# A change to a kernel

A Trainium2 kernel in Tile for eight cores. Each change is traced through the code before it is run; then its result is given, and at the end why.

## The inputs

From the reference program:

~~~python
kernel_name = 'mk_prb_d1_jaxref_r4_2d5e0e'
~~~

The reference program's inputs, by name, type and shape, before any split over the cores:

~~~text
L0_attn_x: bfloat16 [2, 2048, 512]
L0_attn_Wq: bfloat16 [16, 32, 32]
L0_attn_Wdkv: bfloat16 [16, 128, 32]
L0_attn_Wuk: bfloat16 [16, 128, 32]
L0_attn_Wuv: bfloat16 [16, 128, 32]
L0_attn_ln_g: bfloat16 [16, 128]
L0_attn_ln_b: bfloat16 [16, 128]
L0_attn_Wo_h: bfloat16 [16, 32, 32]
L0_attn_Wo: bfloat16 [512, 512]
L0_attn_bo: bfloat16 [512]
L0_ffn_gate_w: bfloat16 [512, 8]
L0_ffn_gate_b: bfloat16 [8]
L0_ffn_expert_w: bfloat16 [8, 512, 512]
L0_ffn_expert_b: bfloat16 [8, 512]
~~~

## The kernel

This version passes the check below.

~~~python
import math
import concourse.bass as bass
from concourse import mybir
F32 = mybir.dt.float32
BF = mybir.dt.bfloat16
AF = mybir.ActivationFunctionType
ALU = mybir.AluOpType
AX = mybir.AxisListType
ET = mybir.EngineType
RG = [list(range(8))]
EPS = 1e-5
NB = 15
I32 = mybir.dt.uint32
def input_shard_spec():
    hd = ("core_a", "core_b")
    return {
        "L0_attn_x": ("hbm", None, None),
        "L0_attn_Wq": (hd, None, None),
        "L0_attn_Wdkv": (hd, None, None),
        "L0_attn_Wuk": (hd, None, None),
        "L0_attn_Wuv": (hd, None, None),
        "L0_attn_ln_g": (hd, None),
        "L0_attn_ln_b": (hd, None),
        "L0_attn_Wo_h": (hd, None, None),
    }
def kernel(tc, ins, outs):
    from contextlib import ExitStack
    with ExitStack() as ctx:
        _body(ctx, tc, ins, outs)
def _body(ctx, tc, ins, outs):
    nc = tc.nc
    x = ins["L0_attn_x"]
    out = outs[0]
    const = ctx.enter_context(tc.sbuf_pool(name="const", bufs=1))
    work = ctx.enter_context(tc.sbuf_pool(name="work", bufs=3))
    pp = ctx.enter_context(tc.sbuf_pool(name="pp", bufs=8))
    ps_sc = ctx.enter_context(tc.psum_pool(name="ps_sc", bufs=3))
    ps_acc = ctx.enter_context(tc.psum_pool(name="ps_acc", bufs=1))
    ps_f = ctx.enter_context(tc.psum_pool(name="ps_f", bufs=1))
    xb = [const.tile([128, 4, 512], BF, name=f"xb{c}") for c in range(4)]
    def load_xb(c, eng=None, n0=0, n1=4):
        (eng or nc.sync).dma_start(
            out=xb[c][:, n0:n1, :],
            in_=x[0, 512 * c + 128 * n0 : 512 * c + 128 * n1, :].rearrange("(n p) d -> p n d", p=128),
        )
    def wload(name, pat, shape, eng=None):
        t = const.tile(shape, BF, name=name)
        (eng or nc.sync).dma_start(out=t[:], in_=pat)
        return t
    load_xb(0, nc.sync, 0, 2)
    pid = nc.partition_id()
    bsel = pid % 2
    gsel = pid // 2
    xo_all = const.tile([128, 4, 512], BF, name="xo_all")
    nc.scalar.dma_start(
        out=xo_all[:].rearrange("p c (o d) -> p c o d", o=1),
        in_=x[0, :, :].rearrange("(c g p) d -> p c g d", c=4, p=128)[:, :, bass.ds(gsel, 1), :],
    )
    nc.scalar.preload_act_table_set("natural_log_exp_and_others")
    wd = wload("wd", ins["L0_attn_Wdkv"][:, :, :].rearrange("h l d -> l h d"), [128, 4, 32])
    g4 = wload("g4", ins["L0_attn_ln_g"][:, :], [4, 128])
    load_xb(0, nc.sync, 2, 4)
    wuk = wload("wuk", ins["L0_attn_Wuk"][:, :, :].rearrange("h l d -> l h d"), [128, 4, 32])
    wq = wload("wq", ins["L0_attn_Wq"][:, :, :].rearrange("h i j -> (h i) j"), [128, 32])
    wuv = wload("wuv", ins["L0_attn_Wuv"][:, :, :].rearrange("h l d -> l h d"), [128, 4, 32])
    woh = wload("woh", ins["L0_attn_Wo_h"][:, :, :].rearrange("h i j -> (h i) j"), [128, 32])
    b4 = wload("b4", ins["L0_attn_ln_b"][:, :], [4, 128])
    load_xb(1)
    bo = wload("bo", ins["L0_attn_bo"][:].partition_broadcast(128), [128, 512])
    gw = wload("gw", ins["L0_ffn_gate_w"][:, :].rearrange("(k p) e -> p k e", p=128), [128, 4, 8])
    gb = wload("gb", ins["L0_ffn_gate_b"][:].partition_broadcast(128), [128, 8])
    ew = ins["L0_ffn_expert_w"]
    eb_in = ins["L0_ffn_expert_b"]
    wo = wload("wo", ins["L0_attn_Wo"][:, :].rearrange("(n p) f -> p n f", p=128), [128, 4, 512])
    wst = ctx.enter_context(tc.sbuf_pool(name="wst", bufs=4))
    dram = ctx.enter_context(tc.tile_pool(name="dram", bufs=1, space=bass.MemoryType.DRAM))
    XN = dram.tile([512, 512], BF, name="XN")
    Y = dram.tile([128 * NB, 512], BF, name="Y")
    def bulk_loads():
        gate = const.tile([128, 24], F32, name="bulk_gate")
        nc.sync.dma_start(out=gate[:], in_=mr[:].rearrange("p n k -> p (n k)"))
        load_xb(2)
        load_xb(3)
    ctx.enter_context(tc.manual_schedule(engines={ET.PE, ET.Activation, ET.DVE, ET.Pool, ET.SP}))
    ident = const.tile([128, 128], BF, name="ident")
    nc.gpsimd.memset(ident[:], 0.0)
    nc.gpsimd.affine_select(
        out=ident[:], in_=ident[:], compare_op=ALU.not_equal, fill=1.0, base=0,
        pattern=[[-1, 128]], channel_multiplier=1,
    )
    epst = const.tile([128, 1], F32, name="epst")
    nc.vector.memset(epst[:], EPS)
    bm = const.tile([128, 128], BF, name="bm")
    nc.vector.memset(bm[:], 0.0)
    bm4 = const.tile([128, 4], BF, name="bm4")
    nc.vector.memset(bm4[:], 0.0)
    for h in range(4):
        nc.vector.memset(bm[32 * h : 32 * h + 32, 32 * h : 32 * h + 32], 1.0)
        nc.vector.memset(bm4[32 * h : 32 * h + 32, h : h + 1], 1.0)
    ones = const.tile([128, 128], BF, name="ones")
    nc.vector.memset(ones[:], 1.0)
    cen = const.tile([128, 128], BF, name="cen")
    nc.vector.tensor_scalar(cen[:], ident[:], 1.0, -1.0 / 128, ALU.mult, ALU.add)
    rev8 = const.tile([128, 8], F32, name="rev8")
    thr = const.tile([128, 4], F32, name="thr")
    blkid = const.tile([128, NB], F32, name="blkid")
    io128 = const.tile([128, 128], F32, name="io128")
    pcol = const.tile([128, 1], F32, name="pcol")
    ccol = const.tile([128, 8], F32, name="ccol")
    lowe = const.tile([128, 8, 8], F32, name="lowe")
    tri = const.tile([128, 128], BF, name="tri")
    def routing_consts():
        def io(t, pattern, base=0, cm=0):
            nc.gpsimd.iota(t, pattern, base=base, channel_multiplier=cm, allow_small_or_imprecise_dtypes=True)
        io(rev8[:], [[-1, 8]], base=8)
        io(thr[:], [[128, 4]])
        io(blkid[:], [[1, NB]])
        io(io128[:], [[1, 128]])
        io(pcol[:], [[0, 1]], cm=1)
        io(ccol[:].rearrange("p (k c) -> p k c", k=2), [[0, 2], [1, 4]])
        io(lowe[:], [[1, 8], [-1, 8]])
        nc.gpsimd.tensor_scalar(lowe[:], lowe[:], 0.0, None, ALU.is_gt)
        nc.gpsimd.affine_select(
            out=tri[:], in_=ones[:], compare_op=ALU.is_gt, fill=0.0, base=0, pattern=[[1, 128]],
            channel_multiplier=-1,
        )
    xnT = const.tile([128, 2048], BF, name="xnT")
    kT = const.tile([128, 2048], BF, name="kT")
    qT = const.tile([128, 2048], BF, name="qT")
    V = const.tile([128, 16, 4, 33], BF, name="V")
    mv = const.tile([128, 4, 2], F32, name="mv")
    rr = const.tile([128, 4], F32, name="rr")
    rl = const.tile([128, 4], F32, name="rl")
    mvo = const.tile([128, 3, 2], F32, name="mvo")
    rlo = const.tile([128, 3], F32, name="rlo")
    mro = const.tile([128, 3, 2], F32, name="mro")
    mo4 = const.tile([128, 4, 2], F32, name="mo4")
    mre = const.tile([128, 8, 6], F32, name="mre")
    mr = const.tile([128, 12, 2], F32, name="mr")
    xn = const.tile([128, 16, 128], BF, name="xn")
    kk = const.tile([128, 16, 4, 32], BF, name="kk")
    pr = const.tile([128, 2048], BF, name="pr")
    snd = [const.tile([128, 8, 128], BF, name=f"snd{e}") for e in range(4)]
    rcv = [const.tile([128, 8, 128], BF, name=f"rcv{e}") for e in range(4)]
    res = [const.tile([128, 512], BF, name=f"res{e}") for e in range(4)]
    evp = ctx.enter_context(tc.sbuf_pool(name="evp", bufs=2))
    evr = {}
    def scratch():
        return ps_sc.tile([128, 2, 512], F32, name="sc", tag="sc")
    def sF():
        return ps_f.tile([128, 512], F32, name="ft", tag="ft")[:]
    def sA():
        return ps_acc.tile([128, 512], F32, name="acc", tag="acc")[:]
    def sS():
        return scratch()[:, 0, :]
    def st_stats(n):
        st = work.tile([128, 6], F32, name="st")
        nc.vector.bn_stats(st[:], xb[n // 4][:, n % 4, :])
        nc.vector.bn_aggr(mv[:, n, :], st[:])
    def st_rsq(n0, n1):
        nc.scalar.activation(rl[:, n0:n1], mv[:, n0:n1, 1], AF.Ln, bias=epst[:])
        nc.scalar.activation(rr[:, n0:n1], rl[:, n0:n1], AF.Exp, scale=-0.5)
    def so_stats(c):
        st = work.tile([128, 6], F32, name="st")
        nc.vector.bn_stats(st[:], xo_all[:, c, :])
        nc.vector.bn_aggr(mvo[:, c - 1, :], st[:])
    def so_rsq():
        nc.vector.tensor_copy(mro[:, :, 0], mvo[:, :, 0])
        nc.scalar.activation(rlo[:], mvo[:, :, 1], AF.Ln, bias=epst[:])
        nc.scalar.activation(mro[:, :, 1], rlo[:], AF.Exp, scale=-0.5)
    def so_gather():
        with tc.collective(replica_groups=RG, shared_outs=[mre[:]], sems=1) as cc:
            (sem,) = cc.sems
            inc = cc.remote_dma_broadcast_einops(
                mre[:], mro[:].rearrange("p c k -> p (c k)"), remote_sem=sem, repeat="R p f -> S p R f"
            )
            cc.wait_inc(sem, inc, acquire=[mre[:]])
    def so_pick():
        nc.vector.tensor_copy(
            mr[:].rearrange("p (c g) k -> p g c k", c=3),
            mre[:].rearrange("p (g b) (c k) -> p g b c k", b=2, c=3)[:, :, bass.ds(bsel, 1), :, :].rearrange(
                "p g b c k -> p g (b c) k"
            ),
        )
    def st_xn(n0, n1, eng=None):
        for n in range(n0, n1):
            m_, r_ = (mv[:, n, 0:1], rr[:, n : n + 1]) if n < 4 else (mr[:, n - 4, 0:1], mr[:, n - 4, 1:2])
            (eng or nc.vector).tensor_scalar(
                xn[:, n, :], xb[n // 4][:, n % 4, bass.ds(gsel * 128, 128)], m_, r_,
                ALU.subtract, ALU.mult,
            )
    def st_B(n0, n1, bank, cp=None):
        t = bank.bitcast(BF)
        for n in range(n0, n1):
            nc.tensor.transpose(t[:, 128 * (n - n0) : 128 * (n - n0) + 128], xn[:, n, :], ident[:])
        return lambda: (cp or nc.vector.tensor_copy)(xnT[:, 128 * n0 : 128 * n1], t[:, 0 : 128 * (n1 - n0)])
    def st_C1(n0, n1, bank):
        cs = slice(128 * n0, 128 * n1)
        t = bank[:, 0 : 128 * (n1 - n0)]
        nc.tensor.matmul(t, Gb[:], xnT[:, cs], start=True, stop=True)
        return lambda: nc.vector.tensor_tensor(pr[:, cs], t, xnT[:, cs], ALU.mult)
    def st_C2(n0, n1, bank, cp=None):
        cs = slice(128 * n0, 128 * n1)
        t = bank[:, 0 : 128 * (n1 - n0)]
        nc.tensor.matmul(t, Qb[:], xnT[:, cs], start=True, stop=True)
        return lambda: (cp or nc.vector.tensor_copy)(qT[:, cs], t)
    vcs = {}
    def st_D(n0, n1, bank):
        m = 4 * (n1 - n0)
        for n in range(n0, n1):
            nc.tensor.matmul(
                bank[:, 4 * (n - n0) : 4 * (n - n0) + 4], pr[:, 128 * n : 128 * n + 128], bm4[:],
                start=True, stop=True,
            )
        def post():
            vc = work.tile([128, 16], F32, name="vc")
            nc.vector.tensor_scalar(vc[:, 0:m], bank[:, 0:m], 0.0, EPS, ALU.max, ALU.add)
            vcs[n0] = vc
        return post
    rks = {}
    def st_rk(n0, n1):
        m = 4 * (n1 - n0)
        vl = work.tile([128, 16], F32, name="vl")
        rk = work.tile([128, 16], F32, name="rk")
        nc.scalar.activation(vl[:, 0:m], vcs[n0][:, 0:m], AF.Ln)
        nc.scalar.activation(rk[:, 0:m], vl[:, 0:m], AF.Exp, scale=-0.5)
        rks[n0] = rk
    def st_kk(n0, n1, eng):
        m = 4 * (n1 - n0)
        eng.tensor_tensor(
            kk[:, n0:n1, :, :].rearrange("p n h d -> p (n h) d"),
            xn[:, n0:n1, :].rearrange("p n (h d) -> p (n h) d", h=4),
            rks[n0][:, 0:m].unsqueeze(2).broadcast_to([128, m, 32]), ALU.mult,
        )
    def st_E(n0, n1, bank, cp=None):
        t = bank.bitcast(BF)
        for n in range(n0, n1):
            nc.tensor.transpose(
                t[:, 128 * (n - n0) : 128 * (n - n0) + 128],
                kk[:, n, :, :].rearrange("p h d -> p (h d)"), ident[:],
            )
        return lambda: (cp or nc.vector.tensor_copy)(kT[:, 128 * n0 : 128 * n1], t[:, 0 : 128 * (n1 - n0)])
    def st_F(n0, n1, bank, cp=None):
        m = n1 - n0
        for n in range(n0, n1):
            nc.tensor.matmul(
                bank[:, 128 * (n - n0) : 128 * (n - n0) + 128], kT[:, 128 * n : 128 * n + 128], Nb[:],
                start=True, stop=True,
            )
        return lambda: (cp or nc.vector.tensor_copy)(
            V[:, n0:n1, :, 0:32], bank[:, 0 : 128 * m].rearrange("p (n h e) -> p n h e", n=m, h=4)
        )
    def scores(u, j, sa, sb):
        for i in range(2):
            kt = 2 * j + i
            q0 = 256 * u + (128 if (j == u and i == 1) else 0)
            n = 256 * (u + 1) - q0
            for h in range(4):
                hs = slice(32 * h, 32 * h + 32)
                nc.tensor.matmul(
                    (sa, sb)[h // 2][:, h % 2, 256 * i : 256 * i + n],
                    kT[hs, 128 * kt : 128 * kt + 128], qT[hs, q0 : q0 + n],
                    start=True, stop=True, tile_position=(32 * h, 0),
                )
    def exps(u, j, sa, sb, mid=None):
        W = 512 if j < u else 384
        P = []
        for s_ in (sa, sb):
            if mid and s_ is sb:
                mid()
            t = pp.tile([128, 2, 512], BF, name="P", tag="P")
            nc.scalar.activation(t[:, :, 0:W], s_[:, :, 0:W], AF.Exp)
            P.append(t)
        if j == u:
            for t in P:
                v = t[:].rearrange("p h (i c) -> p h i c", i=2)[:, :, :, 0:128]
                nc.gpsimd.affine_select(
                    out=v, in_=v, pattern=[[0, 2], [0, 2], [1, 128]], compare_op=ALU.is_ge, fill=0.0,
                    base=0, channel_multiplier=-1,
                )
        return P
    groups = [(u, j) for u in range(8) for j in [u] + list(range(u))]
    G = len(groups)
    SA = {}
    SB = {}
    P = {}
    fbase = const.tile([128, 4, 512], F32, name="fbase")
    xnr = const.tile([128, 4, 512], BF, name="xnr")
    xoT = const.tile([128, 4, 512], BF, name="xoT")
    S8 = const.tile([128, 8], F32, name="S8")
    lg = const.tile([128, 4, 8], F32, name="lg")
    oh = const.tile([128, 2, 4, 8], F32, name="oh")
    Mb = const.tile([128, 4, 8], BF, name="Mb")
    Mc = const.tile([128, 5, 8], BF, name="Mc")
    slot = const.tile([128, 8], F32, name="slot")
    slot_i = const.tile([128, 8], I32, name="slot_i")
    tok_i = const.tile([128, NB], I32, name="tok_i")
    eb_i = const.tile([128, NB], mybir.dt.int32, name="eb_i")
    rh = const.tile([128, 8, 2, NB], BF, name="rh")
    ohl = const.tile([128, 8, 128], BF, name="ohl")
    def own_stats():
        nc.vector.tensor_copy(mo4[:, 0, 0:1], mv[:, :, 0][:, bass.ds(gsel, 1)])
        nc.vector.tensor_copy(mo4[:, 0, 1:2], rr[:, bass.ds(gsel, 1)])
        nc.vector.tensor_copy(mo4[:, 1:4, :], mro[:])
    def own_base(c):
        nc.gpsimd.tensor_tensor(fbase[:, c, :], xo_all[:, c, :], bo[:], ALU.add)
    def own_norm(c):
        nc.vector.tensor_scalar(
            xnr[:, c, :], xo_all[:, c, :], mo4[:, c, 0:1], mo4[:, c, 1:2], ALU.subtract, ALU.mult
        )
    def own_store():
        nc.sync.dma_start(out=XN[:, :].rearrange("(c p) d -> p c d", p=128), in_=xnr[:])
    def own_T(c, bank, cp=None):
        t = bank.bitcast(BF)
        for k in range(4):
            nc.tensor.transpose(t[:, 128 * k : 128 * k + 128], xo_all[:, c, 128 * k : 128 * k + 128], ident[:])
        return lambda: (cp or nc.vector.tensor_copy)(xoT[:, c, :], t[:, 0:512])
    def gate_mm(bank):
        for k in range(4):
            nc.tensor.matmul(bank[:, 32:40], ones[:], gw[:, k, :], start=(k == 0), stop=(k == 3))
        for c in range(4):
            for k in range(4):
                nc.tensor.matmul(
                    bank[:, 8 * c : 8 * c + 8], xoT[:, c, 128 * k : 128 * k + 128], gw[:, k, :],
                    start=(k == 0), stop=(k == 3),
                )
        def post():
            tt = nc.vector.tensor_tensor
            mu = mo4[:, :, 0:1].broadcast_to([128, 4, 8])
            nc.vector.tensor_copy(S8[:], bank[:, 32:40])
            t0 = work.tile([128, 4, 8], F32, name="rt0")
            tt(t0[:], S8[:].unsqueeze(1).broadcast_to([128, 4, 8]), mu, ALU.mult)
            tt(lg[:], bank[:, 0:32].rearrange("p (c e) -> p c e", c=4), t0[:], ALU.subtract)
        return post
    def bcl(ap, n):
        return ap.unsqueeze(2).broadcast_to([ap.shape[0], ap.shape[1], n])
    rev_b = rev8[:].unsqueeze(1).broadcast_to([128, 4, 8])
    def route_top(k):
        tt = nc.vector.tensor_tensor
        if k == 0:
            tt(lg[:], lg[:], mo4[:, :, 1:2].broadcast_to([128, 4, 8]), ALU.mult)
            tt(lg[:], lg[:], gb[:].unsqueeze(1).broadcast_to([128, 4, 8]), ALU.add)
        else:
            nc.vector.scalar_tensor_tensor(lg[:], oh[:, 0], -1e30, lg[:], ALU.mult, ALU.add)
        m = work.tile([128, 4], F32, name="rm")
        nc.vector.reduce_max(m[:], lg[:], axis=AX.X)
        q = work.tile([128, 4, 8], F32, name="rq")
        tt(q[:], lg[:], bcl(m[:], 8), ALU.is_equal)
        tt(q[:], q[:], rev_b, ALU.mult)
        i_ = work.tile([128, 4], F32, name="ri")
        nc.vector.reduce_max(i_[:], q[:], axis=AX.X)
        tt(oh[:, k], rev_b, bcl(i_[:], 8), ALU.is_equal)
        if k == 1:
            tt(Mb[:], oh[:, 0], oh[:, 1], ALU.add)
            nc.vector.memset(Mc[:, 0, :], 0.0)
            for c in range(4):
                tt(Mc[:, c + 1, :], Mc[:, c, :], Mb[:, c, :], ALU.add)
    def rank_mm(bank):
        R = bank[:, 0:32]
        nc.tensor.matmul(R, tri[:], Mb[:].rearrange("p c e -> p (c e)"), start=True, stop=False)
        nc.tensor.matmul(R, ones[:], Mc[:, 0:4, :].rearrange("p c e -> p (c e)"), start=False, stop=True)
        nc.tensor.matmul(bank[:, 32:40], ones[:], Mc[:, 4, :], start=True, stop=True)
        def post():
            tt = nc.vector.tensor_tensor
            q = work.tile([128, 8, 4], F32, name="rc")
            tt(q[:], bcl(bank[:, 32:40], 4), thr[:].unsqueeze(1).broadcast_to([128, 8, 4]), ALU.is_gt)
            nb = work.tile([128, 8], F32, name="rnb")
            nc.vector.reduce_sum(nb[:], q[:], axis=AX.X)
            up = work.tile([128, 8, 8], F32, name="rup")
            tt(up[:], lowe[:], nb[:].unsqueeze(1).broadcast_to([128, 8, 8]), ALU.mult)
            cx = work.tile([128, 8], F32, name="rcx")
            nc.vector.reduce_sum(cx[:], up[:], axis=AX.X)
            sf = work.tile([128, 4, 8], F32, name="rsf")
            nc.vector.scalar_tensor_tensor(
                sf[:], cx[:].unsqueeze(1).broadcast_to([128, 4, 8]), 128.0, R.rearrange("p (c e) -> p c e", c=4),
                ALU.mult, ALU.add,
            )
            for k in range(2):
                t = work.tile([128, 4, 8], F32, name="rst")
                tt(t[:], oh[:, k], sf[:], ALU.mult)
                nc.vector.reduce_sum(slot[:, 4 * k : 4 * k + 4], t[:], axis=AX.X)
            tt(nb[:], nb[:], cx[:], ALU.add)
            eq = work.tile([128, NB, 8], F32, name="req")
            tt(eq[:], bcl(blkid[:], 8), nb[:].unsqueeze(1).broadcast_to([128, NB, 8]), ALU.is_ge)
            ebf = work.tile([128, NB], F32, name="rebf")
            nc.vector.reduce_sum(ebf[:], eq[:], axis=AX.X)
            nc.vector.tensor_scalar(eb_i[:], ebf[:], 7.0, None, ALU.min)
            nc.vector.tensor_copy(slot_i[:], slot[:])
        return post
    def route_inv():
        tt = nc.vector.tensor_tensor
        hi_i = work.tile([128, 8], I32, name="rhi")
        nc.vector.tensor_scalar(hi_i[:], slot_i[:], 7, None, ALU.logical_shift_right)
        hi = work.tile([128, 8], F32, name="rhf")
        nc.vector.tensor_copy(hi[:], hi_i[:])
        lo = work.tile([128, 8], F32, name="rlo_")
        nc.vector.scalar_tensor_tensor(lo[:], hi[:], -128.0, slot[:], ALU.mult, ALU.add)
        tt(ohl[:], bcl(lo[:], 128), io128[:].unsqueeze(1).broadcast_to([128, 8, 128]), ALU.is_equal)
        oq = work.tile([128, 8, NB], F32, name="roq")
        tt(oq[:], bcl(hi[:], NB), blkid[:].unsqueeze(1).broadcast_to([128, 8, NB]), ALU.is_equal)
        nc.vector.tensor_scalar(rh[:, :, 0, :], oq[:], pcol[:], None, ALU.mult)
        tt(rh[:, :, 1, :], oq[:], bcl(ccol[:], NB), ALU.mult)
    def inv_mm(bank):
        for k in range(8):
            nc.tensor.matmul(
                bank[:, 0 : 2 * NB], ohl[:, k, :], rh[:, k, :, :].rearrange("p a b -> p (a b)"),
                start=(k == 0), stop=(k == 7),
            )
        def post():
            t1 = work.tile([128, NB], F32, name="rt1")
            nc.vector.tensor_copy(t1[:], bank[:, 0:NB])
            nc.vector.scalar_tensor_tensor(tok_i[:], bank[:, NB : 2 * NB], 128.0, t1[:], ALU.mult, ALU.add)
        return post
    we, be, xg, xgT, ft = {}, {}, {}, {}, {}
    def blk_load(i):
        e_ = nc.sync.value_load(eb_i[0:1, i : i + 1], min_val=0, max_val=7)
        we[i] = wst.tile([128, 4, 512], BF, name="we", tag="we")
        nc.sync.dma_start(
            out=we[i][:].rearrange("p (x k) o -> p x k o", x=1),
            in_=ew[bass.ds(e_, 1), :, :].rearrange("e (k p) o -> p e k o", p=128),
        )
        be[i] = wst.tile([128, 512], BF, name="be", tag="be")
        nc.sync.dma_start(
            out=be[i][:], in_=eb_in[bass.ds(e_, 1), :].rearrange("e o -> (e o)").partition_broadcast(128)
        )
    def blk_gather(i):
        xg[i] = wst.tile([128, 512], BF, name="xg", tag="xg")
        nc.gpsimd.indirect_dma_start(
            xg[i][:], None, XN[:, :], bass.IndirectOffsetOnAxis(ap=tok_i[:, i : i + 1], axis=0)
        )
    def blk_T(i, bank):
        t = bank.bitcast(BF)
        for k in range(4):
            nc.tensor.transpose(t[:, 128 * k : 128 * k + 128], xg[i][:, 128 * k : 128 * k + 128], ident[:])
        xgT[i] = wst.tile([128, 512], BF, name="xgT", tag="xgT")
        return lambda: nc.vector.tensor_copy(xgT[i][:], t[:, 0:512])
    def blk_mm(i):
        ft[i] = sF()
        for k in range(4):
            nc.tensor.matmul(
                ft[i], xgT[i][:, 128 * k : 128 * k + 128], we[i][:, k, :], start=(k == 0), stop=(k == 3)
            )
    def blk_post(i):
        z = work.tile([128, 512], BF, name="z")
        nc.vector.tensor_tensor(z[:], ft.pop(i), be[i][:], ALU.add)
        y = work.tile([128, 512], BF, name="y")
        nc.vector.tensor_scalar(y[:], z[:], 0.0, None, ALU.max)
        nc.sync.dma_start(out=Y[128 * i : 128 * i + 128, :], in_=y[:])
    yg = const.tile([128, 8, 512], BF, name="yg")
    def comb_gather(c):
        for k in range(2):
            nc.gpsimd.indirect_dma_start(
                yg[:, 4 * k + c, :], None, Y[:, :], bass.IndirectOffsetOnAxis(ap=slot_i[:, 4 * k + c : 4 * k + c + 1], axis=0)
            )
    def comb_add(c):
        t = work.tile([128, 512], F32, name="ysum")
        nc.vector.tensor_tensor(t[:], yg[:, c, :], yg[:, 4 + c, :], ALU.add)
        nc.vector.scalar_tensor_tensor(fbase[:, c, :], t[:], 0.5, fbase[:, c, :], ALU.mult, ALU.add)
    woT = const.tile([128, 4, 512], BF, name="woT")
    def prep_wo(k, bank):
        t = bank.bitcast(BF)
        for n in range(4):
            nc.tensor.transpose(t[:, 128 * n : 128 * n + 128], wo[:, n, 128 * k : 128 * k + 128], ident[:])
        return lambda: nc.vector.tensor_copy(woT[:, k, :], t[:, 0:512])
    def pv(u, j, P_, acc, first):
        for i in range(2):
            kt = 2 * j + i
            for h in range(4):
                for qb in range(2):
                    if j == u and i == 1:
                        if qb == 0:
                            continue
                        c0 = 256
                    else:
                        c0 = 256 * i + 128 * qb
                    nc.tensor.matmul(
                        acc[:, qb, h, :], P_[h // 2][:, h % 2, c0 : c0 + 128], V[:, kt, h, :],
                        start=(first and i == 0 and h == 0 and qb == 0), stop=(j == u - 1 or u == 0),
                        skip_group_check=True,
                    )
    fo = {}
    def finish_dve(u, acc):
        rd = work.tile([128, 8], F32, name="rd")
        av = acc.rearrange("p b h e -> p (b h) e")
        nc.vector.reciprocal(rd[:], av[:, :, 32])
        o = work.tile([128, 8, 32], BF, name="o")
        nc.vector.tensor_tensor(
            o[:], av[:, :, 0:32], rd[:].unsqueeze(2).broadcast_to([128, 8, 32]), ALU.mult
        )
        fo[u] = o
    def finish_T(u, bank):
        t = bank.bitcast(BF)
        of = fo[u][:].rearrange("p (b h) e -> p b (h e)", b=2)
        for b in range(2):
            nc.tensor.transpose(t[:, 128 * b : 128 * b + 128], of[:, b, :], ident[:])
        h = 2 * (u % 2)
        return lambda: nc.vector.tensor_scalar(
            snd[u // 2][:].rearrange("p (g b) q -> p g b q", b=2)[:, h : h + 2, bass.ds(bsel, 1), :],
            t[:, 0:256].rearrange("p (g b q) -> p g b q", g=2, b=1),
            cvT[:], None, ALU.add,
        )
    def exchange(e):
        with tc.collective(replica_groups=RG, shared_outs=[rcv[e][:]], sems=1) as cc:
            (sem,) = cc.sems
            inc = cc.remote_dma_broadcast_einops(
                rcv[e][:], snd[e][:].rearrange("p s q -> p (s q)"), remote_sem=sem,
                rearrange="R p (S q) -> S p R q",
            )
            cc.wait_inc(sem, inc, acquire=[rcv[e][:]])
    def outproj(e, bank):
        rv = rcv[e][:].rearrange("p (g b) q -> p g b q", b=2)
        for g in range(4):
            nc.tensor.matmul(
                bank, rv[:, g, bass.ds(bsel, 1), :].rearrange("p b q -> p (b q)"), woT[:, g, :],
                start=(g == 0), stop=(g == 3),
            )
        return lambda: nc.vector.tensor_tensor(res[e][:], bank, fbase[:, e, :], ALU.add)
    def gather(e):
        evr[e] = evp.tile([128, 8, 512], BF, name="evr", tag="evr")
        with tc.collective(replica_groups=RG, shared_outs=[evr[e][:]], sems=1) as cc:
            (sem,) = cc.sems
            inc = cc.remote_dma_broadcast_einops(
                evr[e][:], res[e][:], remote_sem=sem, repeat="R p f -> S p R f"
            )
            cc.wait_inc(sem, inc, acquire=[evr[e][:]])
        for b in range(2):
            nc.sync.dma_start(
                out=out[b, 512 * e : 512 * e + 512, :].rearrange("(g q) d -> q g d", q=128),
                in_=evr[e][:].rearrange("p (g b) d -> p g b d", b=2)[:, :, b, :],
            )
    nc.gpsimd.memset(V[:, :, :, 32:33], 1.0)
    for e in range(4):
        nc.gpsimd.memset(snd[e][:], 0.0)
    st_stats(0)
    st_stats(1)
    st_rsq(0, 2)
    p = sF()
    nc.tensor.matmul(p[:, 0:128], cen[:], wd[:].rearrange("p h d -> p (h d)"), start=True, stop=True)
    wc = const.tile([128, 128], BF, name="wc")
    nc.scalar.copy(wc[:], p[:, 0:128])
    p2 = sA()
    nc.tensor.matmul(p2[:, 0:4], g4[:], ident[0:4, 0:4], start=True, stop=True)
    gbT = const.tile([128, 8], BF, name="gbT")
    nc.scalar.copy(gbT[:, 0:4], p2[:, 0:4])
    st_xn(0, 2)
    def masked(bank, lhsT, rhs, name, scale=1.0):
        nc.tensor.matmul(bank[:, 0:128], lhsT, rhs, start=True, stop=True)
        t = const.tile([128, 128], BF, name=name)
        nc.vector.scalar_tensor_tensor(t[:], bank[:, 0:128], scale, bm[:], ALU.mult, ALU.mult)
        return t
    def blk(src, name):
        t = const.tile([128, 4, 32], BF, name=name)
        nc.gpsimd.tensor_tensor(
            t[:], src[:].unsqueeze(1).broadcast_to([128, 4, 32]),
            bm[:].rearrange("p (h d) -> p h d", h=4), ALU.mult,
        )
        return t[:].rearrange("p h d -> p (h d)")
    def transp(bank, src, name):
        qb = bank.bitcast(BF)
        nc.tensor.transpose(qb[:, 0:128], src, ident[:])
        t = const.tile([128, 128], BF, name=name)
        nc.scalar.copy(t[:], qb[:, 0:128])
        return t
    wq_b = blk(wq, "wq_b")
    woh_b = blk(woh, "woh_b")
    Gb = masked(sS(), wc[:], wc[:], "Gb", 1.0 / 128)
    b = st_B(0, 2, sS(), nc.scalar.copy)
    wcg = const.tile([128, 4, 32], BF, name="wcg")
    nc.vector.tensor_tensor(
        wcg[:], wc[:].rearrange("p (h d) -> p h d", h=4),
        gbT[:, 0:4].unsqueeze(2).broadcast_to([128, 4, 32]), ALU.mult,
    )
    wcgf = wcg[:].rearrange("p h d -> p (h d)")
    b()
    st_stats(2)
    wqT = transp(sS(), wq_b, "wqT")
    T1 = masked(sA(), wuk[:].rearrange("p h d -> p (h d)"), wcgf, "T1")
    b = st_C1(0, 2, sF())
    b()
    st_stats(3)
    q = sS()
    nc.tensor.matmul(q[:, 0:128], wqT[:], T1[:], start=True, stop=True)
    Qb = const.tile([128, 128], BF, name="Qb")
    nc.scalar.mul(Qb[:], q[:, 0:128], 1.0 / math.sqrt(128.0))
    b = st_D(0, 2, sS())
    b()
    st_rk(0, 2)
    b = st_C2(0, 2, sS(), nc.scalar.copy)
    b()
    st_rsq(2, 4)
    so_stats(1)
    st_kk(0, 2, nc.vector)
    b = st_E(0, 2, sF())
    st_xn(2, 4)
    b()
    so_stats(2)
    SA[0] = scratch()
    SB[0] = scratch()
    scores(*groups[0], SA[0], SB[0])
    so_stats(3)
    def mid0():
        so_rsq()
        so_gather()
    P[0] = exps(*groups[0], SA[0], SB[0], mid0)
    b = st_B(2, 4, sA())
    b()
    T2 = masked(sF(), wuv[:].rearrange("p h d -> p (h d)"), wcgf, "T2")
    b = st_C1(2, 4, sS())
    b()
    b = st_C2(2, 4, sA())
    b()
    b = st_D(2, 4, sF())
    b()
    st_rk(2, 4)
    wohT = transp(sS(), woh_b, "wohT")
    own_stats()
    st_kk(2, 4, nc.vector)
    b = st_E(2, 4, sA())
    b()
    so_pick()
    bulk_loads()
    st_xn(4, 8)
    q = sF()
    nc.tensor.matmul(q[:, 0:128], T2[:], wohT[:], start=True, stop=True)
    nc.tensor.matmul(q[:, 128:132], b4[:], ident[0:4, 0:4], start=True, stop=True)
    Nb = const.tile([128, 128], BF, name="Nb")
    nc.vector.tensor_copy(Nb[:], q[:, 0:128])
    nc.vector.tensor_copy(gbT[:, 4:8], q[:, 128:132])
    cvT = const.tile([128, 1], F32, name="cvT")
    bwb = const.tile([128, 1], BF, name="bwb")
    def bias_col1(bank):
        nc.tensor.matmul(bank[:, 0:4], wuv[:].rearrange("p h d -> p (h d)"), gbT[:, 4:8], start=True, stop=True)
        def post():
            bws = const.tile([128, 4], F32, name="bws")
            nc.vector.tensor_tensor(bws[:], bank[:, 0:4], bm4[:], ALU.mult)
            bw1 = const.tile([128, 1], F32, name="bw1")
            nc.vector.reduce_sum(bw1[:], bws[:], axis=AX.X)
            nc.vector.tensor_copy(bwb[:], bw1[:])
        return post
    def bias_col2(bank):
        nc.tensor.matmul(bank[:, 0:1], wohT[:], bwb[:], start=True, stop=True)
        return lambda: nc.vector.tensor_copy(cvT[:], bank[:, 0:1])
    ex = {g: [] for g in range(G + 2)}
    pre = {g: [] for g in range(G + 2)}
    dv = {g: [] for g in range(G + 2)}
    ac = {g: [] for g in range(G + 2)}
    po = {g: [] for g in range(G + 2)}
    rx = {g: [] for g in range(G)}
    ap_ = {g: [] for g in range(G + 2)}
    rx[0] += [lambda k: st_B(4, 8, k), lambda k: st_F(0, 4, k)]
    pre[0] += [routing_consts]
    ex[0] += [lambda k: st_C1(4, 8, k), lambda k: st_C2(4, 8, k)]
    rx[1] += [lambda k: st_E(4, 8, k), bias_col1]
    ap_[1] += [lambda: st_rk(4, 8)]
    pre[1] += [lambda: st_kk(4, 8, nc.vector)]
    ex[1] += [lambda k: own_T(0, k), lambda k: own_T(1, k)]
    ex[2] += [lambda k: own_T(2, k)]
    rx[2] += [bias_col2, lambda k: st_F(4, 8, k), lambda k: own_T(3, k)]
    rx[3] += [gate_mm]
    dv[2] += [lambda: own_norm(0), lambda: own_norm(1), lambda: own_norm(2), lambda: own_norm(3), own_store]
    dv[3] += [lambda: route_top(0), lambda: route_top(1)]
    ex[4] += [rank_mm]
    dv[4] += [route_inv, lambda: st_xn(8, 12)]
    rx[5] += [inv_mm]
    ex[5] += [lambda k: st_B(8, 12, k)]
    ex[6] += [lambda k: st_C1(8, 12, k), lambda k: st_C2(8, 12, k)]
    ex[7] += [lambda k: st_D(8, 12, k)]
    ap_[8] += [lambda: st_rk(8, 12)]
    pre[8] += [lambda: st_kk(8, 12, nc.vector)]
    ex[8] += [lambda k: st_E(8, 12, k)]
    ex[9] += [lambda k: st_F(8, 12, k)]
    for k_ in range(4):
        ex[(3, 26, 27, 27)[k_]] += [lambda k, k_=k_: prep_wo(k_, k)]
    dv[12] += [lambda: st_xn(12, 14)]
    dv[13] += [lambda: st_xn(14, 16)]
    ex[14] += [lambda k: st_B(12, 16, k)]
    ex[15] += [lambda k: st_C1(12, 16, k)]
    ex[17] += [lambda k: st_C2(12, 16, k)]
    ex[18] += [lambda k: st_D(12, 16, k)]
    ap_[19] += [lambda: st_rk(12, 16)]
    pre[19] += [lambda: st_kk(12, 16, nc.vector)]
    ex[19] += [lambda k: st_E(12, 16, k)]
    ex[20] += [lambda k: st_F(12, 16, k)]
    for c in range(4):
        pre[10 + c] += [lambda c=c: own_base(c)]
    fblk = {11 + i: i for i in range(NB)}
    for g, i in fblk.items():
        po[g - 4] += [lambda i=i: blk_load(i), lambda i=i: blk_gather(i)]
        ex[g - 1] += [lambda k, i=i: blk_T(i, k)]
    po[26] += [lambda: comb_gather(0), lambda: comb_gather(1)]
    po[27] += [lambda: comb_gather(2), lambda: comb_gather(3)]
    dv[28] += [lambda: comb_add(0)]
    dv[29] += [lambda: comb_add(1)]
    dv[30] += [lambda: comb_add(2)]
    dv[31] += [lambda: comb_add(3)]
    ends = {}
    for g, (u, j) in enumerate(groups):
        ends[u] = g
    for u in range(7):
        ex[ends[u] + 2] = [lambda k, u=u: finish_T(u, k)] + ex[ends[u] + 2]
        if u % 2 == 1:
            po[ends[u] + 2] += [lambda u=u: exchange(u // 2)]
    for e, s_ in ((0, 29), (1, 31), (2, 33)):
        ex[s_] += [lambda k, e=e: outproj(e, k)]
        po[s_] += [lambda e=e: gather(e)]
    acc = {}
    def do_pv(g):
        u, j = groups[g]
        first = j == u
        if first:
            acc[u] = sA()[:, 0:264].rearrange("p (b h e) -> p b h e", b=2, h=4)
        pv(u, j, P.pop(g), acc[u], first)
        if g == ends[u]:
            finish_dve(u, acc[u])
    def extras(g, x_):
        assert len(ex[g]) <= 2 or g + 2 >= G, (g, len(ex[g]))
        posts = [f(x_[:, i, :]) for i, f in enumerate(ex[g])]
        for f in posts:
            f()
    def rounds(fs):
        for f in fs:
            f(sF())()
    SA[1] = scratch()
    for g in range(G):
        if g + 1 < G:
            SB[g + 1] = scratch()
            scores(*groups[g + 1], SA[g + 1], SB[g + 1])
            for f in ap_[g]:
                f()
            P[g + 1] = exps(*groups[g + 1], SA[g + 1], SB[g + 1])
        for f in pre[g]:
            f()
        rounds(rx[g])
        if g >= 1:
            do_pv(g - 1)
        if g + 2 < G:
            SA[g + 2] = scratch()
        if ex[g]:
            extras(g, SA[g + 2] if g + 2 < G else scratch())
        if g == 0:
            rounds([lambda k: st_D(4, 8, k)])
        if g in fblk:
            blk_mm(fblk[g])
            blk_post(fblk[g])
        for f in dv[g] + ac[g] + po[g]:
            f()
    do_pv(G - 1)
    x_ = scratch()
    finish_T(7, x_[:, 0, :])()
    exchange(3)
    x_ = scratch()
    outproj(3, x_[:, 0, :])()
    gather(3)
~~~

## The check

Each version is built for the chip and then run in the instruction-level simulator with its race detector on. The run must end, and the outputs must be finite and agree with the reference within bounds. A version can fail by a data race, a semaphore race, a deadlock, NaN or inf, wrong values, a read of memory that it has not written, or a refusal by the build. The simulator fills memory that was never written with NaN and refuses most reads of bytes that still belong to an earlier tile. Tile gives a tile its slot at its first write; tiles of one tag take their slots in the order in which the code first writes them, while other ready work may be reordered; a deadlock over slots is found when the kernel is built.

## Change 1, to the kernel above

~~~diff
--- before.py
+++ after.py
@@ -52,20 +52,20 @@
     bsel = pid % 2
     gsel = pid // 2
     xo_all = const.tile([128, 4, 512], BF, name="xo_all")
-    nc.scalar.dma_start(
-        out=xo_all[:].rearrange("p c (o d) -> p c o d", o=1),
-        in_=x[0, :, :].rearrange("(c g p) d -> p c g d", c=4, p=128)[:, :, bass.ds(gsel, 1), :],
-    )
     nc.scalar.preload_act_table_set("natural_log_exp_and_others")
     wd = wload("wd", ins["L0_attn_Wdkv"][:, :, :].rearrange("h l d -> l h d"), [128, 4, 32])
     g4 = wload("g4", ins["L0_attn_ln_g"][:, :], [4, 128])
     load_xb(0, nc.sync, 2, 4)
     wuk = wload("wuk", ins["L0_attn_Wuk"][:, :, :].rearrange("h l d -> l h d"), [128, 4, 32])
     wq = wload("wq", ins["L0_attn_Wq"][:, :, :].rearrange("h i j -> (h i) j"), [128, 32])
+    load_xb(1)
     wuv = wload("wuv", ins["L0_attn_Wuv"][:, :, :].rearrange("h l d -> l h d"), [128, 4, 32])
     woh = wload("woh", ins["L0_attn_Wo_h"][:, :, :].rearrange("h i j -> (h i) j"), [128, 32])
+    nc.sync.dma_start(
+        out=xo_all[:].rearrange("p c (o d) -> p c o d", o=1),
+        in_=x[0, :, :].rearrange("(c g p) d -> p c g d", c=4, p=128)[:, :, bass.ds(gsel, 1), :],
+    )
     b4 = wload("b4", ins["L0_attn_ln_b"][:, :], [4, 128])
-    load_xb(1)
     bo = wload("bo", ins["L0_attn_bo"][:].partition_broadcast(128), [128, 512])
     gw = wload("gw", ins["L0_ffn_gate_w"][:, :].rearrange("(k p) e -> p k e", p=128), [128, 4, 8])
     gb = wload("gb", ins["L0_ffn_gate_b"][:].partition_broadcast(128), [128, 8])
@@ -77,7 +77,7 @@
     XN = dram.tile([512, 512], BF, name="XN")
     Y = dram.tile([128 * NB, 512], BF, name="Y")
     def bulk_loads():
-        gate = const.tile([128, 24], F32, name="bulk_gate")
+        gate = const.tile([128, 16], F32, name="bulk_gate")
         nc.sync.dma_start(out=gate[:], in_=mr[:].rearrange("p n k -> p (n k)"))
         load_xb(2)
         load_xb(3)
@@ -104,7 +104,7 @@
     rev8 = const.tile([128, 8], F32, name="rev8")
     thr = const.tile([128, 4], F32, name="thr")
     blkid = const.tile([128, NB], F32, name="blkid")
-    io128 = const.tile([128, 128], F32, name="io128")
+    io128 = const.tile([128, 128], BF, name="io128")
     pcol = const.tile([128, 1], F32, name="pcol")
     ccol = const.tile([128, 8], F32, name="ccol")
     lowe = const.tile([128, 8, 8], F32, name="lowe")
@@ -128,15 +128,15 @@
     kT = const.tile([128, 2048], BF, name="kT")
     qT = const.tile([128, 2048], BF, name="qT")
     V = const.tile([128, 16, 4, 33], BF, name="V")
-    mv = const.tile([128, 4, 2], F32, name="mv")
-    rr = const.tile([128, 4], F32, name="rr")
-    rl = const.tile([128, 4], F32, name="rl")
-    mvo = const.tile([128, 3, 2], F32, name="mvo")
-    rlo = const.tile([128, 3], F32, name="rlo")
-    mro = const.tile([128, 3, 2], F32, name="mro")
+    mv = const.tile([128, 8, 2], F32, name="mv")
+    rr = const.tile([128, 8], F32, name="rr")
+    rl = const.tile([128, 8], F32, name="rl")
+    mvo = const.tile([128, 2, 2], F32, name="mvo")
+    rlo = const.tile([128, 2], F32, name="rlo")
+    mro = const.tile([128, 2, 2], F32, name="mro")
     mo4 = const.tile([128, 4, 2], F32, name="mo4")
-    mre = const.tile([128, 8, 6], F32, name="mre")
-    mr = const.tile([128, 12, 2], F32, name="mr")
+    mre = const.tile([128, 8, 4], F32, name="mre")
+    mr = const.tile([128, 8, 2], F32, name="mr")
     xn = const.tile([128, 16, 128], BF, name="xn")
     kk = const.tile([128, 16, 4, 32], BF, name="kk")
     pr = const.tile([128, 2048], BF, name="pr")
@@ -163,7 +163,7 @@
     def so_stats(c):
         st = work.tile([128, 6], F32, name="st")
         nc.vector.bn_stats(st[:], xo_all[:, c, :])
-        nc.vector.bn_aggr(mvo[:, c - 1, :], st[:])
+        nc.vector.bn_aggr(mvo[:, c - 2, :], st[:])
     def so_rsq():
         nc.vector.tensor_copy(mro[:, :, 0], mvo[:, :, 0])
         nc.scalar.activation(rlo[:], mvo[:, :, 1], AF.Ln, bias=epst[:])
@@ -177,14 +177,14 @@
             cc.wait_inc(sem, inc, acquire=[mre[:]])
     def so_pick():
         nc.vector.tensor_copy(
-            mr[:].rearrange("p (c g) k -> p g c k", c=3),
-            mre[:].rearrange("p (g b) (c k) -> p g b c k", b=2, c=3)[:, :, bass.ds(bsel, 1), :, :].rearrange(
+            mr[:].rearrange("p (c g) k -> p g c k", c=2),
+            mre[:].rearrange("p (g b) (c k) -> p g b c k", b=2, c=2)[:, :, bass.ds(bsel, 1), :, :].rearrange(
                 "p g b c k -> p g (b c) k"
             ),
         )
     def st_xn(n0, n1, eng=None):
         for n in range(n0, n1):
-            m_, r_ = (mv[:, n, 0:1], rr[:, n : n + 1]) if n < 4 else (mr[:, n - 4, 0:1], mr[:, n - 4, 1:2])
+            m_, r_ = (mv[:, n, 0:1], rr[:, n : n + 1]) if n < 8 else (mr[:, n - 8, 0:1], mr[:, n - 8, 1:2])
             (eng or nc.vector).tensor_scalar(
                 xn[:, n, :], xb[n // 4][:, n % 4, bass.ds(gsel * 128, 128)], m_, r_,
                 ALU.subtract, ALU.mult,
@@ -299,9 +299,13 @@
     rh = const.tile([128, 8, 2, NB], BF, name="rh")
     ohl = const.tile([128, 8, 128], BF, name="ohl")
     def own_stats():
-        nc.vector.tensor_copy(mo4[:, 0, 0:1], mv[:, :, 0][:, bass.ds(gsel, 1)])
-        nc.vector.tensor_copy(mo4[:, 0, 1:2], rr[:, bass.ds(gsel, 1)])
-        nc.vector.tensor_copy(mo4[:, 1:4, :], mro[:])
+        nc.vector.tensor_copy(
+            mo4[:, 0:2, 0:1], mv[:, :, 0].rearrange("p (c g) -> p c g", c=2)[:, :, bass.ds(gsel, 1)]
+        )
+        nc.vector.tensor_copy(
+            mo4[:, 0:2, 1:2], rr[:].rearrange("p (c g) -> p c g", c=2)[:, :, bass.ds(gsel, 1)]
+        )
+        nc.vector.tensor_copy(mo4[:, 2:4, :], mro[:])
     def own_base(c):
         nc.gpsimd.tensor_tensor(fbase[:, c, :], xo_all[:, c, :], bo[:], ALU.add)
     def own_norm(c):
@@ -335,6 +339,10 @@
     def bcl(ap, n):
         return ap.unsqueeze(2).broadcast_to([ap.shape[0], ap.shape[1], n])
     rev_b = rev8[:].unsqueeze(1).broadcast_to([128, 4, 8])
+    def max8(dst, src):
+        nc.vector.reduce_max(dst, src, axis=AX.X)
+    def sum8(dst, src):
+        nc.vector.reduce_sum(dst, src, axis=AX.X)
     def route_top(k):
         tt = nc.vector.tensor_tensor
         if k == 0:
@@ -343,12 +351,12 @@
         else:
             nc.vector.scalar_tensor_tensor(lg[:], oh[:, 0], -1e30, lg[:], ALU.mult, ALU.add)
         m = work.tile([128, 4], F32, name="rm")
-        nc.vector.reduce_max(m[:], lg[:], axis=AX.X)
+        max8(m[:], lg[:])
         q = work.tile([128, 4, 8], F32, name="rq")
         tt(q[:], lg[:], bcl(m[:], 8), ALU.is_equal)
         tt(q[:], q[:], rev_b, ALU.mult)
         i_ = work.tile([128, 4], F32, name="ri")
-        nc.vector.reduce_max(i_[:], q[:], axis=AX.X)
+        max8(i_[:], q[:])
         tt(oh[:, k], rev_b, bcl(i_[:], 8), ALU.is_equal)
         if k == 1:
             tt(Mb[:], oh[:, 0], oh[:, 1], ALU.add)
@@ -360,42 +368,47 @@
         nc.tensor.matmul(R, tri[:], Mb[:].rearrange("p c e -> p (c e)"), start=True, stop=False)
         nc.tensor.matmul(R, ones[:], Mc[:, 0:4, :].rearrange("p c e -> p (c e)"), start=False, stop=True)
         nc.tensor.matmul(bank[:, 32:40], ones[:], Mc[:, 4, :], start=True, stop=True)
-        def post():
-            tt = nc.vector.tensor_tensor
-            q = work.tile([128, 8, 4], F32, name="rc")
-            tt(q[:], bcl(bank[:, 32:40], 4), thr[:].unsqueeze(1).broadcast_to([128, 8, 4]), ALU.is_gt)
-            nb = work.tile([128, 8], F32, name="rnb")
-            nc.vector.reduce_sum(nb[:], q[:], axis=AX.X)
-            up = work.tile([128, 8, 8], F32, name="rup")
-            tt(up[:], lowe[:], nb[:].unsqueeze(1).broadcast_to([128, 8, 8]), ALU.mult)
-            cx = work.tile([128, 8], F32, name="rcx")
-            nc.vector.reduce_sum(cx[:], up[:], axis=AX.X)
-            sf = work.tile([128, 4, 8], F32, name="rsf")
-            nc.vector.scalar_tensor_tensor(
-                sf[:], cx[:].unsqueeze(1).broadcast_to([128, 4, 8]), 128.0, R.rearrange("p (c e) -> p c e", c=4),
-                ALU.mult, ALU.add,
-            )
-            for k in range(2):
-                t = work.tile([128, 4, 8], F32, name="rst")
-                tt(t[:], oh[:, k], sf[:], ALU.mult)
-                nc.vector.reduce_sum(slot[:, 4 * k : 4 * k + 4], t[:], axis=AX.X)
-            tt(nb[:], nb[:], cx[:], ALU.add)
-            eq = work.tile([128, NB, 8], F32, name="req")
-            tt(eq[:], bcl(blkid[:], 8), nb[:].unsqueeze(1).broadcast_to([128, NB, 8]), ALU.is_ge)
-            ebf = work.tile([128, NB], F32, name="rebf")
-            nc.vector.reduce_sum(ebf[:], eq[:], axis=AX.X)
-            nc.vector.tensor_scalar(eb_i[:], ebf[:], 7.0, None, ALU.min)
-            nc.vector.tensor_copy(slot_i[:], slot[:])
-        return post
+        return lambda: nc.vector.tensor_copy(RN[:], bank[:, 0:40])
+    RN = const.tile([128, 40], F32, name="RN")
+    hi = const.tile([128, 8], F32, name="rhf")
+    nb = const.tile([128, 8], F32, name="rnb")
+    cx = const.tile([128, 8], F32, name="rcx")
+    lo = const.tile([128, 8], BF, name="rlo_")
+    def route_slots():
+        tt = nc.vector.tensor_tensor
+        R = RN[:, 0:32].rearrange("p (c e) -> p c e", c=4)
+        q = work.tile([128, 8, 4], F32, name="rc")
+        tt(q[:], bcl(RN[:, 32:40], 4), thr[:].unsqueeze(1).broadcast_to([128, 8, 4]), ALU.is_gt)
+        sum8(nb[:], q[:])
+        up = work.tile([128, 8, 8], F32, name="rup")
+        tt(up[:], lowe[:], nb[:].unsqueeze(1).broadcast_to([128, 8, 8]), ALU.mult)
+        sum8(cx[:], up[:])
+        cx128 = work.tile([128, 8], F32, name="rcx128")
+        nc.vector.tensor_scalar(cx128[:], cx[:], 128.0, None, ALU.mult)
+        sf = work.tile([128, 4, 8], F32, name="rsf")
+        tt(sf[:], cx128[:].unsqueeze(1).broadcast_to([128, 4, 8]), R, ALU.add)
+        t = work.tile([128, 8, 8], F32, name="rst")
+        for k in range(2):
+            tt(t[:, 4 * k : 4 * k + 4, :], oh[:, k], sf[:], ALU.mult)
+        sum8(slot[:], t[:])
+    def route_slots2():
+        tt = nc.vector.tensor_tensor
+        nc.vector.tensor_copy(slot_i[:], slot[:])
+        hi_i = work.tile([128, 8], I32, name="rhi")
+        nc.vector.tensor_scalar(hi_i[:], slot_i[:], 7, None, ALU.logical_shift_right)
+        nc.vector.tensor_copy(hi[:], hi_i[:])
+        nc.vector.scalar_tensor_tensor(lo[:], hi[:], -128.0, slot[:], ALU.mult, ALU.add)
+        tt(nb[:], nb[:], cx[:], ALU.add)
+        eq = work.tile([128, NB, 8], F32, name="req")
+        tt(eq[:], bcl(blkid[:], 8), nb[:].unsqueeze(1).broadcast_to([128, NB, 8]), ALU.is_ge)
+        ebf = work.tile([128, NB], F32, name="rebf")
+        sum8(ebf[:], eq[:])
+        nc.vector.tensor_scalar(eb_i[:], ebf[:], 7.0, None, ALU.min)
     def route_inv():
         tt = nc.vector.tensor_tensor
-        hi_i = work.tile([128, 8], I32, name="rhi")
-        nc.vector.tensor_scalar(hi_i[:], slot_i[:], 7, None, ALU.logical_shift_right)
-        hi = work.tile([128, 8], F32, name="rhf")
-        nc.vector.tensor_copy(hi[:], hi_i[:])
-        lo = work.tile([128, 8], F32, name="rlo_")
-        nc.vector.scalar_tensor_tensor(lo[:], hi[:], -128.0, slot[:], ALU.mult, ALU.add)
-        tt(ohl[:], bcl(lo[:], 128), io128[:].unsqueeze(1).broadcast_to([128, 8, 128]), ALU.is_equal)
+        nc.vector.tensor_tensor(
+            ohl[:], bcl(lo[:], 128), io128[:].unsqueeze(1).broadcast_to([128, 8, 128]), ALU.is_equal
+        )
         oq = work.tile([128, 8, NB], F32, name="roq")
         tt(oq[:], bcl(hi[:], NB), blkid[:].unsqueeze(1).broadcast_to([128, 8, NB]), ALU.is_equal)
         nc.vector.tensor_scalar(rh[:, :, 0, :], oq[:], pcol[:], None, ALU.mult)
@@ -577,55 +590,51 @@
     T1 = masked(sA(), wuk[:].rearrange("p h d -> p (h d)"), wcgf, "T1")
     b = st_C1(0, 2, sF())
     b()
-    st_stats(3)
     q = sS()
     nc.tensor.matmul(q[:, 0:128], wqT[:], T1[:], start=True, stop=True)
     Qb = const.tile([128, 128], BF, name="Qb")
     nc.scalar.mul(Qb[:], q[:, 0:128], 1.0 / math.sqrt(128.0))
     b = st_D(0, 2, sS())
+    st_stats(3)
     b()
     st_rk(0, 2)
     b = st_C2(0, 2, sS(), nc.scalar.copy)
     b()
     st_rsq(2, 4)
-    so_stats(1)
     st_kk(0, 2, nc.vector)
     b = st_E(0, 2, sF())
     st_xn(2, 4)
     b()
-    so_stats(2)
+    st_stats(4)
     SA[0] = scratch()
     SB[0] = scratch()
     scores(*groups[0], SA[0], SB[0])
-    so_stats(3)
-    def mid0():
-        so_rsq()
-        so_gather()
-    P[0] = exps(*groups[0], SA[0], SB[0], mid0)
-    b = st_B(2, 4, sA())
-    b()
-    T2 = masked(sF(), wuv[:].rearrange("p h d -> p (h d)"), wcgf, "T2")
+    b = st_B(2, 4, sA(), nc.scalar.copy)
+    b()
+    P[0] = exps(*groups[0], SA[0], SB[0])
+    st_stats(5)
     b = st_C1(2, 4, sS())
     b()
-    b = st_C2(2, 4, sA())
-    b()
+    b2 = st_C2(2, 4, sA())
+    b2()
     b = st_D(2, 4, sF())
+    st_stats(6)
     b()
     st_rk(2, 4)
-    wohT = transp(sS(), woh_b, "wohT")
-    own_stats()
+    T2 = masked(sS(), wuv[:].rearrange("p h d -> p (h d)"), wcgf, "T2")
+    wohT = transp(sF(), woh_b, "wohT")
+    st_stats(7)
     st_kk(2, 4, nc.vector)
+    st_rsq(4, 8)
     b = st_E(2, 4, sA())
-    b()
-    so_pick()
-    bulk_loads()
     st_xn(4, 8)
+    b()
     q = sF()
     nc.tensor.matmul(q[:, 0:128], T2[:], wohT[:], start=True, stop=True)
     nc.tensor.matmul(q[:, 128:132], b4[:], ident[0:4, 0:4], start=True, stop=True)
     Nb = const.tile([128, 128], BF, name="Nb")
-    nc.vector.tensor_copy(Nb[:], q[:, 0:128])
-    nc.vector.tensor_copy(gbT[:, 4:8], q[:, 128:132])
+    nc.scalar.copy(Nb[:], q[:, 0:128])
+    nc.scalar.copy(gbT[:, 4:8], q[:, 128:132])
     cvT = const.tile([128, 1], F32, name="cvT")
     bwb = const.tile([128, 1], BF, name="bwb")
     def bias_col1(bank):
@@ -647,23 +656,32 @@
     po = {g: [] for g in range(G + 2)}
     rx = {g: [] for g in range(G)}
     ap_ = {g: [] for g in range(G + 2)}
-    rx[0] += [lambda k: st_B(4, 8, k), lambda k: st_F(0, 4, k)]
-    pre[0] += [routing_consts]
+    rx[0] += [lambda k: st_B(4, 8, k), lambda k: st_F(0, 4, k, nc.scalar.copy)]
+    pre[0] += [routing_consts, lambda: so_stats(2)]
     ex[0] += [lambda k: st_C1(4, 8, k), lambda k: st_C2(4, 8, k)]
+    ap_[1] += [lambda: st_rk(4, 8)]
+    pre[1] += [lambda: so_stats(3), lambda: st_kk(4, 8, nc.vector)]
     rx[1] += [lambda k: st_E(4, 8, k), bias_col1]
-    ap_[1] += [lambda: st_rk(4, 8)]
-    pre[1] += [lambda: st_kk(4, 8, nc.vector)]
-    ex[1] += [lambda k: own_T(0, k), lambda k: own_T(1, k)]
-    ex[2] += [lambda k: own_T(2, k)]
-    rx[2] += [bias_col2, lambda k: st_F(4, 8, k), lambda k: own_T(3, k)]
-    rx[3] += [gate_mm]
-    dv[2] += [lambda: own_norm(0), lambda: own_norm(1), lambda: own_norm(2), lambda: own_norm(3), own_store]
-    dv[3] += [lambda: route_top(0), lambda: route_top(1)]
-    ex[4] += [rank_mm]
-    dv[4] += [route_inv, lambda: st_xn(8, 12)]
-    rx[5] += [inv_mm]
+    ac[1] += [so_rsq, own_stats]
+    rx[2] += [bias_col2, lambda k: st_F(4, 8, k)]
+    po[1] += [so_gather]
+    ex[2] += [lambda k: own_T(0, k, nc.scalar.copy)]
+    rx[3] += [lambda k: own_T(1, k), lambda k: own_T(2, k), lambda k: own_T(3, k)]
+    rx[4] += [gate_mm]
+    pre[3] += [so_pick, bulk_loads]
+    dv[2] += [lambda: own_norm(0), lambda: own_norm(1)]
+    dv[3] += [lambda: own_norm(2), lambda: own_norm(3), own_store]
+    dv[4] += [lambda: route_top(0)]
+    dv[5] += [lambda: route_top(1)]
+    rx[6] += [rank_mm]
+    dv[6] += [route_slots]
+    dv[7] += [route_slots2]
+    dv[8] += [route_inv]
+    rx[9] += [inv_mm]
+    dv[4] += [lambda: st_xn(8, 12)]
     ex[5] += [lambda k: st_B(8, 12, k)]
-    ex[6] += [lambda k: st_C1(8, 12, k), lambda k: st_C2(8, 12, k)]
+    rx[6] += [lambda k: st_C1(8, 12, k)]
+    ex[6] += [lambda k: st_C2(8, 12, k)]
     ex[7] += [lambda k: st_D(8, 12, k)]
     ap_[8] += [lambda: st_rk(8, 12)]
     pre[8] += [lambda: st_kk(8, 12, nc.vector)]
~~~

### Trace

1. The hunks, in order.
 - Loads: `xo_all` goes from the scalar queue to `nc.sync`, and `load_xb(1)` moves ahead of `wuv`.
 - `bulk_gate` becomes [128,16].
 - `io128` becomes BF.
 - `mv`, `rr`, `rl` grow to 8 entries. `mvo`, `rlo`, `mro` shrink to 2, `mre` to [128,8,4], `mr` to [128,8,2].
 - `so_stats` indexes `c - 2`; `so_pick` uses c=2; `st_xn` splits at n < 8; `own_stats` covers two c values from `mv`/`rr`.
 - Helpers `max8` and `sum8` are added.
 - `rank_mm` now only copies into `RN`. Its arithmetic goes to `route_slots` and `route_slots2`, with const tiles `RN`, `hi`, `nb`, `cx`, `lo`.
 - Prologue: reordered stats, banks and copies; the gather leaves it.
 - Loop tables: `so_*`, `own_T`, `gate_mm`, `route_*`, `rank_mm` and `inv_mm` take later trips, and `st_C1(8,12)` moves to `rx[6]`.

2. Loads. `xo_all` is first read by `so_stats(2)` in `pre[0]`, after its DMA in the code, so Tile tracks that dependency. The slice by `gsel` keeps the same shape on both sides. `xb[1]` is loaded before `st_stats(4)`. Nothing reads either of them under another name.

3. Shapes of the statistics. `so_stats(2)` writes `mvo[:,0,:]` and `so_stats(3)` writes `mvo[:,1,:]`, so both entries are filled before `so_rsq` in `ac[1]`. The broadcast sends 2*2 = 4 values into `mre` [128,8,4]. `so_pick` views `mr` as c=2, g=4, index 4c+g, and `st_xn` reads `mr[:, n - 8]`. For n=8 that is c=0, g=0, which is token tile 8; for n=15 it is c=1, g=3. The gate DMA moves 8*2 = 16 columns, equal to the new [128,16].

4. `own_stats`. The source `mv[:, :, 0].rearrange(... c=2)[:, :, ds]` is [128,2,1] and the destination `mo4[:, 0:2, 0:1]` is [128,2,1]. Could `rr` be unwritten for 4..7? `st_rsq(4, 8)` runs in the prologue after `st_stats(4)` to `st_stats(7)`, and `own_stats` runs in `ac[1]`. The line `mo4[:, 2:4, :], mro[:]` matches two entries. The first reader, `own_norm(0)`, is in `dv[2]`.

5. Precision of `io128` and `lo`. Both hold integers 0..127, which BF16 represents exactly, so `is_equal` gives the same one-hot. `slot` stays F32.

6. Prologue banks. `SA[0]` and `SB[0]` take two of the three `sc` slots. `st_C1(2, 4, sS())` takes the third and is drained by `b()`. `T2` on `sS()` then reuses a slot after the exps have read the scores. `st_D(2, 4, sF())` is drained by `b()` before `transp(sF(), ...)`. `sA()` passes from st_B to st_C2 (`b2()`) to st_E (`b()`), each drained before the next. Does `st_xn(4, 8)` between st_E and its post matter? It writes xn 4..7 only and uses no PSUM bank. No slot cycle appears.

7. Extras count. `ends` is u0→0, u1→2, u2→5, u3→9. The `finish_T` entries land on ex[2], ex[4], ex[7], ex[11]. ex[2] holds finish_T(0) and own_T(0), two. ex[7] holds finish_T(2) and st_D(8,12), two. ex[6] holds st_C2 alone. The assertion `len(ex[g]) <= 2` holds at these. `st_C1(8,12)` in rx[6] reads xnT from ex[5], and st_C2 in ex[6] follows.

8. The third and fourth projection blocks. `so_gather` is in `po[1]`, `so_pick` and `bulk_loads` in `pre[3]`, `st_xn(8,12)` in `dv[4]`. `mr` and `xb[2]` are both written before that read.

9. Gate and top-2. `own_T(0)` is in ex[2], 1 to 3 in rx[3], `gate_mm` in rx[4], `route_top(0)` in dv[4], `route_top(1)` in dv[5], `rank_mm` in rx[6]. `Mb` and `Mc` are complete in dv[5]. `RN` is bound before the first call of `rank_mm` and written in rx[6], ahead of dv[6]. `RN[:, 32:40]` carries the counts. In `route_slots`, k=0 and k=1 fill `t[:, 0:8, :]`, and `sum8(slot[:], t[:])` gives the same 8 slots as before.

10. Consumers of the routing result. Who reads `eb_i` and `tok_i` first? The unchanged lines are `fblk = {11 + i: i for i in range(NB)}` and `po[g - 4] += [lambda i=i: blk_load(i), lambda i=i: blk_gather(i)]`. For i=0, g=11, so both are in po[7]. For i=1 they are in po[8], for i=2 in po[9], and for i=14 in po[21].

11. `blk_load(0)` reads `eb_i[0:1, 0:1]` in po[7]. `route_slots2` writes `eb_i` in dv[7], and the loop runs `dv[g] + ac[g] + po[g]`, so that write comes first in the same trip.

12. `blk_gather(0)` reads `tok_i[:, 0:1]` as the offset of `indirect_dma_start`. The only writer of `tok_i` is the post of `inv_mm`: `scalar_tensor_tensor(tok_i[:], bank[:, NB : 2 * NB], ...)`. Before the change it sat in rx[5], two trips ahead of po[7]. Now `rx[9] += [inv_mm]`. Could a reorder put it first? `route_inv`, which feeds it, is itself in dv[8], after po[7] in the traced code, and `manual_schedule` names all five engines. A read recorded before the write makes the write wait on the read (WAR), never the reverse.

13. By trips: trip 7 gathers with `tok_i` column 0 unwritten, trip 8 gathers column 1 unwritten, and trip 9 writes `tok_i` in rounds before po[9] gathers column 2. So exactly blocks 0 and 1 gather from never-written offsets. No memset or other tile fills `tok_i`; it is a const tile with its own name. As a uint32 index, the fill pattern would also lie far outside the 512 rows of XN.

14. Remaining: `comb_gather(0)` in po[26] reads `slot_i` from dv[7]. The const growth is under 1 KiB, partly repaid by `io128` losing 256 bytes.

15. Weighing. The `tok_i` fault needs no timing luck: program order alone puts two reads ahead of the only write. Every other move has its writer ahead of its reader. The forecast is a read of unwritten memory at `blk_gather(0)`. A smaller chance is that the builder reports the read of a tile without a slot as its own refusal.

Verdict before the run: it reads memory that it has not written, or goes out of bounds (chance of passing: 3 in 100).

### Result

The version read memory that it had not written, or went out of bounds.

~~~text
concourse.bass_interp.WorkerFailure: Worker process crashed during simulation: 2 (exit code 1), 3 (exit code 1), 4 (exit code 1), 6 (exit code 1), 7 (exit code 1)
Worker 2 raised RuntimeError: Attempt to read data for sbuf tensor tok_i_232 (id: 74) accessed memory that's uninitialized
(The other workers' errors are in this exception's `raised`, and on stderr.)
~~~

## Trying a fix

Step 13 found it: `tok_i_232` (id: 74), which worker 2 read uninitialized, is the `tok_i` gathered from in `po[7]` and `po[8]` before `rx[9]`. Holding only those two gathers until `po[9]` suffices: their transposes start in `ex[10]`, and the spread routing stays.

~~~diff
--- before.py
+++ after.py
@@ -704,5 +704,6 @@
     fblk = {11 + i: i for i in range(NB)}
     for g, i in fblk.items():
-        po[g - 4] += [lambda i=i: blk_load(i), lambda i=i: blk_gather(i)]
+        po[g - 4] += [lambda i=i: blk_load(i)]
+        po[max(g - 4, 9)] += [lambda i=i: blk_gather(i)]
         ex[g - 1] += [lambda k, i=i: blk_T(i, k)]
     po[26] += [lambda: comb_gather(0), lambda: comb_gather(1)]
~~~

Trip 9 runs `rx` before `po`, so `tok_i` is written before gathers 0, 1 and 2, and `blk_T(0)` follows in `ex[10]`. These three fit the four `xg` slots and keep their order; block 4 reuses slot 0 only in `po[11]`. The loads keep their trips, after `eb_i` in `dv[7]`. What remains is a fault elsewhere in the large change that the crash hid; the other writers precede their readers, so a pass is likely. Chance of passing: 87 in 100.

The patched version passed the check.

The run confirms that gathers 0 and 1, held until `po[9]`, read a written `tok_i`, and that no second fault stops the check; the patched version was not run on a chip. The patch cures the fault and adds no more order than needed. It gives up two trips of lead for gather 0 and one for gather 1, which now share trip 9 with gather 2.

## Why change 1 failed

The deciding rule is that a read needs an earlier write in the traced code; it comes from the message and the code's order. Before the change `inv_mm` sat in `rx[5]`, two trips ahead of the first gather; any place behind `route_inv` and ahead of that gather in the traced code would have served, since Tile then makes the gather wait for the write. A chip would be harmed (not run): blocks 0 and 1 would take leftover bytes as row numbers, giving wrong rows or, by the Trainium skill's hang guide, possibly a DMA abort on an invalid address.

The trace in hindsight. The forecast was right, and by the real cause. Steps 12 and 13 decided it, and both hold; g = 11, 12, 13 less 4 gives trips 7, 8, 9. Step 13's remark that the fill pattern would lie far outside the 512 rows of XN follows from the NaN fill, since a NaN has all its exponent bits set and so is a very large number as a uint32; the run stopped at the uninitialized read, so no such index was reported. The result closes step 15's doubt about a build refusal: the build passed and the simulator raised the error. Step 11's reading of `eb_i` is supported by the patched version, which leaves `blk_load` in its trips and passes.

To carry over. When a software-pipelined kernel moves the producer of a tile to a later trip, list every trip-numbered consumer of that tile, including DMAs that read it as offsets and consumers whose trip is computed, as in `po[g - 4]`, and check that the first ones still come after the write in the traced code.
